# A change to a kernel

A Trainium2 kernel in raw Bass. Each change is traced through the code before it is run; then its result is given, and at the end why.

## The inputs

The reference program's inputs, by name, type and shape:

~~~text
L0_attn_a_x: float32 [16, 256, 128]
L0_attn_a_w_in: float32 [384, 128]
L0_attn_a_b_in: float32 [384]
L0_attn_a_w_out: float32 [128, 128]
L0_attn_a_b_out: float32 [128]
L0_attn_b_W_x: float32 [128, 96]
L0_attn_b_W_dt: float32 [64, 128]
L0_attn_b_b_dt: float32 [128]
L0_attn_b_A_log: float32 [128, 16]
L0_attn_b_D: float32 [128]
L0_attn_b_W_out: float32 [128, 128]
L0_attn_b_b_out: float32 [128]
L0_ffn_gate_w: float32 [128, 8]
L0_ffn_w1: float32 [8, 128, 512]
L0_ffn_w2: float32 [8, 512, 128]
~~~

## The kernel

This version passes the check below. Parts that the changes do not touch are left out, as marked.

~~~python
from contextlib import ExitStack
import concourse.bass as bass
from concourse import mybir
P = 128
F32 = mybir.dt.float32
BF16 = mybir.dt.bfloat16
F32R = mybir.dt.float32r
U32 = mybir.dt.uint32
ALU = mybir.AluOpType
ACT = mybir.ActivationFunctionType
AX = mybir.AxisListType
LN_EPS = 1e-5
SCAN_EPS = 1e-12
class Progress:
    def __init__(self, sem, events):
        self.sem, self.events, self.told = sem, events, 0
    def at(self, event, b):
        return self.sem, b * len(self.events) + (self.events.index(event) + 1)
    def done(self, event):
# ... lines 20 to 26 stand in the diff
    H = 16
    DH = D // H
    E, _, FF = w1.shape
    FC = FF // P
    R = W_dt.shape[0]
    N = A_logT.shape[0] // D
    SCALE = float(DH) ** -0.5
    assert D == P and T == 2 and FC == 4 and E == 8 and N == 16
# ... lines 35 to 40 stand in the diff
    ctx = ExitStack()
    with ctx:
        def sb(name, shape, dt=F32):
            return ctx.enter_context(nc.sbuf_tensor(name, shape, dt))
        def bank(name):
            return ctx.enter_context(nc.psum_tensor(name, [P, 512], F32))
        def sem(name):
            return ctx.enter_context(nc.semaphore(name))
        ident = sb("ident", [P, P])
        upto = sb("upto", [P, P])
        after = sb("after", [P, P])
# ... lines 52 to 64 stand in the diff
        wx_s = sb("wx_s", [P, R + 2 * N])
        wdt_s = sb("wdt_s", [R, P])
        bdt_s = sb("bdt_s", [P, P])
        Abc = sb("Abc", [P, N * D])
        D_s = sb("D_s", [P, P])
        wout_s = sb("wout_s", [P, P])
# ... lines 71 to 76 left out
        xin = sb("xin", [P, T, P])
# ... lines 78 to 81 left out
        a_st = sb("a_st", [P, T, 6])
        a_mv = sb("a_mv", [P, T, 2])
        a_lv = sb("a_lv", [P, T])
# ... lines 85 to 100 stand in the diff
        s_lv = sb("s_lv", [P, T])
        s_rs = sb("s_rs", [P, T])
        u_s = sb("u_s", [P, T, P])
        uT = sb("uT", [P, L])
        dlrT = sb("dlrT", [R, L])
# ... lines 106 to 113 stand in the diff
        Ea = sb("Ea", [P, T, N * D])
        rr = sb("rr", [P, T, N * D])
# ... lines 116 to 123 stand in the diff
        p_lv = sb("p_lv", [P, T])
        p_rs = sb("p_rs", [P, T])
        p_xn = sb("p_xn", [P, T, P])
        p_xnT = sb("p_xnT", [P, L])
# ... lines 128 to 138 left out
        xs = sb("xs", [P, T, E, P])
        xsT_h = sb("xsT_h", [P, E, L], F32R)
        xsT_l = sb("xsT_l", [P, E, L], F32R)
        hid_h = sb("hid_h", [P, 2, FC, L], F32R)
        hid_l = sb("hid_l", [P, 2, FC, L], F32R)
        accT = sb("accT", [P, L])
# ... lines 145 to 148 left out
        sc = [bank(f"sc_bank{n}") for n in range(NSC)]
        ma = bank("mix_bank")
        mp = bank("prep_bank")
        w_attn, w_scan, w_gate, w_w1, w_w2 = (sem(f"w_{n}") for n in ("attn", "scan", "gate", "w1", "w2"))
        c_pool, c_dve, c_act = sem("const_pool"), sem("const_dve"), sem("const_act")
# ... lines 154 to 163 stand in the diff
                                              "X1", "P4", "X2", "P5", "X3", "P6", "X4", "y0", "P7", "X5", "X6", "X7", "y", "yD", "x3"])
        scan_act = Progress(sem("scan_act"), ["ln", "rstd", "uT", "dlr", "bc", "exp", "log", "R", "E0"]
                            + [f"{w}{k - (w != 'E')}" for k in range(1, CHUNKS) for w in "ELr"] + [f"L{CHUNKS - 1}", f"r{CHUNKS - 1}", "yT"])
        scan_pe = Progress(sem("scan_pe"), ["uT", "xdbl", "dpre", "R"] + [f"S{k}" for k in chunks] + ["yT", "out"])
        scan_pool = Progress(sem("scan_pool"), [f"arg{k}" for k in chunks] + ["uD", "xb"])
        prep_dve, prep_act, prep_pe, prep_pool, exp_pe, exp_act, exp_dve, fin_pe, fin_act, fin_dve = ({} for _ in range(10))
        for ly in (1, 2):
            prep_dve[ly] = Progress(sem(f"prep{ly}_dve"), ["st0", "stats0", "stats1", "xn0", "xn", "lg", "top0", "top1", "topi",
                                                           "diff", "sum", "rec", "w", "hot", "hotw", "comb"]
                                    + [f"xs{r}" for r in range(E // 2)])
            prep_act[ly] = Progress(sem(f"prep{ly}_act"), ["ln", "rstd", "xnT", "texp"] + [f"xs{r}" for r in range(E // 2)])
            prep_pe[ly] = Progress(sem(f"prep{ly}_pe"), ["xnT", "lg"] + [f"xs{r}" for r in range(E // 2)])
            prep_pool[ly] = Progress(sem(f"prep{ly}_pool"), ["xs0", "xs1"])
            exp_pe[ly] = Progress(sem(f"exp{ly}_pe"), [f"h{e}{w}" for e in range(E) for w in range(2)] + ["sum"])
            exp_act[ly] = Progress(sem(f"exp{ly}_act"), [f"h{e}{w}" for e in range(E) for w in range(2)])
            exp_dve[ly] = Progress(sem(f"exp{ly}_dve"), [f"h{e}{w}" for e in range(E) for w in range(2)])
            fin_pe[ly] = Progress(sem(f"fin{ly}_pe"), ["t"])
            fin_act[ly] = Progress(sem(f"fin{ly}_act"), ["acc"])
            fin_dve[ly] = Progress(sem(f"fin{ly}_dve"), ["x"])
        def has(b):
            return not isinstance(b, int) or 0 <= b < NSEQ
        def wait_latest(eng, *uses):
            for progress, event, b in uses:
                if has(b):
                    eng.wait_ge(*progress.at(event, b))
                    return
# ... lines 190 to 196 stand in the diff
                phase2(i)
            for i in range(4):
                step(i)
            with eng.Fori(4, NSEQ - 1) as i:
                step(i)
            for i in range(NSEQ - 1, NSEQ + 3):
# ... lines 203 to 215 stand in the diff
        @block.sync
        def _(sp):
            def load_x(b):
                if not isinstance(b, int) or b > 0:
                    sp.wait_ge(*attn_pool.at("xb", b - 1))
                sp.dma_start(xin[:], x_v[b]).then_inc(s_xin, 16)
            def store(b):
# ... lines 223 to 229 stand in the diff
            sp.dma_start(gate_s[:], gate_w).then_inc(w_gate, 16)
            sp.dma_start(w1_s.rearrange("p (e f) -> p e f", e=E), w1.rearrange("e d f -> d e f")).then_inc(w_w1, 16)
            sp.dma_start(w2_s.rearrange("p (e k d) -> p e k d", e=E, k=FC),
# ... lines 233 to 243 left out
                phase1(i)
                phase2(i)
            for i in range(NSEQ - 1, NSEQ + 3):
# ... lines 247 to 253 stand in the diff
            for dst, src in ((wx_s, W_x), (wdt_s, W_dt), (wout_s, W_out)):
                pool.dma_start(dst[:], src).then_inc(w_scan, 16)
            for dst, src in ((bdt_s, b_dt), (Abc, A_logT), (D_s, D_skip), (bout_s, b_out2)):
                pool.dma_start(dst[:], src.partition_broadcast(P)).then_inc(w_scan, 16)
            pool.memset(ident[:], 0.0).then_inc(c_pool, 1)
            pool.memset(upto[:], 1.0).then_inc(c_pool, 1)
            pool.memset(after[:], 1.0).then_inc(c_pool, 1)
            pool.memset(ones[:], 1.0).then_inc(c_pool, 1)
# ... lines 262 to 266 left out
            pool.affine_select(out=ident[:], in_=ident[:], compare_op=ALU.not_equal, fill=1.0, base=0,
# ... lines 268 to 272 left out
            pool.wait_ge(w_attn, W_ATTN)
            pool.wait_ge(w_scan, W_SCAN)
            def attn_residual(b):
# ... lines 276 to 288 stand in the diff
            def scan_rest(b):
                pool.wait_ge(*scan_dve.at("u", b))
                wait_latest(pool, (scan_dve, "x3", b - 1))
                pool.tensor_tensor(uD[:], u_s[:], D_s[:].unsqueeze(1).broadcast_to([P, T, P]),
                                   ALU.mult).then_inc(*scan_pool.done("uD"))
                pool.tensor_tensor(xb2[:], x2[:], bout_s[:].unsqueeze(1).broadcast_to([P, T, P]),
                                   ALU.add).then_inc(*scan_pool.done("xb"))
            def prep_scale(ly, b, c):
                pool.wait_ge(*prep_dve[ly].at("comb", b))
                if c == 0:
                    if ly == 2:
                        wait_latest(pool, (prep_pe[1], f"xs{E // 2 - 1}", b + 1), (prep_pe[2], f"xs{E // 2 - 1}", b - 1))
                    else:
                        wait_latest(pool, (prep_pe[2], f"xs{E // 2 - 1}", b - 2), (prep_pe[1], f"xs{E // 2 - 1}", b - 1))
                pool.tensor_tensor(xs[:, c], p_xn[:, c].unsqueeze(1).broadcast_to([P, E, P]),
# ... lines 304 to 327 left out
        def _(act):
# ... lines 329 to 331 left out
            act.activation(Abc[:], Abc[:], ACT.Exp).then_inc(c_act, 1)
            act.wait_ge(w_w1, 16)
            act.activation(w1_h[:], w1_s, ACT.Copy).then_inc(c_act, 1)
            act.wait_ge(w_w2, 16)
            act.activation(w2_h[:], w2_s, ACT.Copy).then_inc(c_act, 1)
            def rstd(progress, dve, b, mv, lv, rs):
                act.wait_ge(*dve.at("stats1", b))
                act.activation(lv[:], mv[:, :, 1], ACT.Ln, bias=ln_eps[:]).then_inc(*progress.done("ln"))
                act.wait_ge(*progress.at("ln", b))
                act.activation(rs[:], lv[:], ACT.Exp, scale=-0.5).then_inc(*progress.done("rstd"))
# ... lines 342 to 352 stand in the diff
                act.activation(probs[:, r % NSC, 1], sc[r % NSC][:, L:2 * L], ACT.Exp, bias=nmx[:, c, h + 1:h + 2],
# ... lines 354 to 360 stand in the diff
            def scan_xdbl(b):
                act.wait_ge(*scan_pe.at("xdbl", b))
                act.activation(dlrT[:], ma[0:R, 0:L], ACT.Copy).then_inc(*scan_act.done("dlr"))
                act.activation(bc[:], ma[:, L:L + T * 2 * N].rearrange("p (c n) -> p c n", c=T),
# ... lines 365 to 373 stand in the diff
                               ACT.Copy).then_inc(*scan_act.done("R"))
            def scan_E(b, k):
                c, s, _ = quarter(k)
                act.wait_ge(*scan_pool.at(f"arg{k}", b))
                act.activation(Ea[:, c, s], Ea[:, c, s], ACT.Exp).then_inc(*scan_act.done(f"E{k}"))
            def scan_L(b, k):
                c, s, _ = quarter(k)
                act.wait_ge(*scan_act.at(f"E{k}", b))
                if k == 0:
                    wait_latest(act, (scan_dve, f"X{CHUNKS - 1}", b - 1))
                act.activation(rr[:, c, s], Ea[:, c, s], ACT.Ln, bias=scan_eps[:]).then_inc(*scan_act.done(f"L{k}"))
            def scan_r(b, k):
                c, s, _ = quarter(k)
                act.wait_ge(*scan_act.at(f"L{k}", b))
                act.activation(rr[:, c, s], rr[:, c, s], ACT.Exp, scale=-1.0).then_inc(*scan_act.done(f"r{k}"))
            def scan_exps(b, k):
                if k < CHUNKS:
                    scan_E(b, k)
                if k > 0:
                    scan_L(b, k - 1)
# ... lines 394 to 400 stand in the diff
            def prep_texp(ly, b):
                act.wait_ge(*prep_dve[ly].at("diff", b))
                act.activation(texp[:], tdiff[:], ACT.Exp).then_inc(*prep_act[ly].done("texp"))
            def prep_xsT(ly, b, r):
                act.wait_ge(*prep_pe[ly].at(f"xs{r}", b))
                wait_latest(act, *((exp_pe[l], f"h{2 * r + 1}1", n) for l, n in previous_pass(ly, b)))
                act.activation(xsT_h[:, 2 * r:2 * r + 2, :], round_bank(r)[:].rearrange("p (e t) -> p e t", e=2),
                               ACT.Copy).then_inc(*prep_act[ly].done(f"xs{r}"))
            def fin_acc(ly, b):
                act.wait_ge(*exp_pe[ly].at("sum", b))
                act.activation(accT[:], acc[:, 0:L], ACT.Copy).then_inc(*fin_act[ly].done("acc"))
# ... lines 412 to 415 left out
            def phase1(i):
                for half in range(HALVES + 1):
# ... lines 418 to 421 left out
                    if half <= 1 and has(i - 2):
                        scan_exps(i - 2, 7 + half)
                    if half == 0 and has(i):
# ... lines 425 to 432 stand in the diff
                        rstd(prep_act[2], prep_dve[2], i - 2, p_mv, p_lv, p_rs)
                    if half == 8 and has(i - 2):
                        prep_xnT(2, i - 2)
# ... lines 436 to 439 left out
                    if has(i):
                        for r in attn_rounds(half - 1):
                            attn_exp(i, r)
                    if half % 2 == 0 and half < HALVES and has(i - 1):
                        hidden(1, i - 1, half // 2, 0)
            def phase2(i):
                for half in range(HALVES + 1):
# ... lines 447 to 470 left out
                    if 9 <= half < HALVES and has(i - 1):
                        scan_exps(i - 1, half - 9)
                    if half == 15 and has(i + 1):
                        rstd(attn_act, attn_dve, i + 1, a_mv, a_lv, a_rs)
                    if half % 2 == 0 and half < HALVES and has(i - 2):
                        hidden(2, i - 2, half // 2, 0)
            run(act, phase1, phase2)
# ... lines 478 to 491 stand in the diff
            dve.wait_ge(c_act, 3)
            dve.tensor_tensor(w2_l[:], w2_s, w2_h[:].bitcast(F32), ALU.subtract).then_inc(c_dve, 1)
            def stats(progress, b, src, st, mv):
                dve.bn_stats(st[:, 0, :], src[:, 0, :])
                dve.bn_stats(st[:, 1, :], src[:, 1, :]).then_inc(*progress.done("st0"))
                dve.wait_ge(*progress.at("st0", b))
                dve.memset(tick[:], 0.0)
                dve.bn_aggr(mv[:, 0, :], st[:, 0, :]).then_inc(*progress.done("stats0"))
                dve.bn_aggr(mv[:, 1, :], st[:, 1, :]).then_inc(*progress.done("stats1"))
            def normalise(progress, act_progress, b, src, mv, rs, dst, events):
                dve.wait_ge(*act_progress.at("rstd", b))
                for c in range(T):
                    dve.tensor_scalar(dst[:, c, :], src[:, c, :], mv[:, c, 0:1], rs[:, c:c + 1], ALU.subtract,
                                      ALU.mult).then_inc(*progress.done(events[c]))
            def attn_stats(b):
                dve.wait_ge(s_xin, 16 * (b + 1))
# ... lines 508 to 524 stand in the diff
            def attn_out(b):
                dve.wait_ge(*attn_act.at(f"exp{ROUNDS - 1}", b))
                dve.reciprocal(rz[:], Z[:]).then_inc(*attn_dve.done("rz"))
# ... lines 528 to 534 stand in the diff
                dve.wait_ge(*attn_pe.at("out", b))
                wait_latest(dve, (fin_dve[1], "x", b - 1))
                dve.wait_ge(*attn_pool.at("xb", b))
                dve.tensor_tensor(x1[:], mp[:, 0:T * P].rearrange("p (c d) -> p c d", c=T), xb1[:],
                                  ALU.add).then_inc(*attn_dve.done("x1"))
            def scan_stats(b):
                dve.wait_ge(*fin_dve[1].at("x", b))
                stats(scan_dve, b, x2, s_st, s_mv)
            def scan_norm(b):
                normalise(scan_dve, scan_act, b, x2, s_mv, s_rs, u_s, ("u0", "u"))
            def scan_dpre(b):
                dve.wait_ge(*scan_pe.at("dpre", b))
                dve.tensor_tensor(dpre[:], ma[:, 0:T * P].rearrange("p (c d) -> p c d", c=T),
                                  bdt_s[:].unsqueeze(1).broadcast_to([P, T, P]), ALU.add).then_inc(*scan_dve.done("dpre"))
                dve.wait_ge(*scan_dve.at("dpre", b))
                dve.scalar_tensor_tensor(out=dneg[:], in0=dpre[:], scalar=-1.0, in1=dpre[:], op0=ALU.mult,
# ... lines 551 to 557 stand in the diff
            def scan_inputs(b, k):
                c, _, states = quarter(k)
                dve.wait_ge(*scan_act.at(f"E{k}", b))
                if k == 0:
                    dve.wait_ge(*scan_dve.at("du", b))
                for n in states:
                    s = slice(n * D, (n + 1) * D)
                    last = dve.scalar_tensor_tensor(out=Pb[:, c, s], in0=Ea[:, c, s], scalar=bc[:, c, n:n + 1],
                                                    in1=du[:, c, :], op0=ALU.mult, op1=ALU.mult)
                last.then_inc(*scan_dve.done(f"P{k}"))
            def scan_weigh(b, k):
                c, _, states = quarter(k)
                dve.wait_ge(*scan_pe.at(f"S{k}", b))
                dve.wait_ge(*scan_act.at(f"r{k}", b))
                for n in states:
                    s = slice(n * D, (n + 1) * D)
                    last = dve.scalar_tensor_tensor(out=Ea[:, c, s], in0=sc[k % NSC][:, (n % 4) * D:(n % 4 + 1) * D],
                                                    scalar=bc[:, c, N + n:N + n + 1], in1=rr[:, c, s], op0=ALU.mult, op1=ALU.mult)
                last.then_inc(*scan_dve.done(f"X{k}"))
            def scan_y(b, c):
                dve.wait_ge(*scan_dve.at(f"X{4 * c + 3}", b))
                dve.tensor_reduce(y_s[:, c, :], Ea[:, c].rearrange("p (n d) -> p d n", n=N), AX.X,
                                  ALU.add).then_inc(*scan_dve.done("y" if c else "y0"))
# ... lines 581 to 587 stand in the diff
                dve.wait_ge(*scan_pool.at("xb", b))
                dve.tensor_tensor(x3[:], mp[:, 0:T * P].rearrange("p (c d) -> p c d", c=T), xb2[:],
                                  ALU.add).then_inc(*scan_dve.done("x3"))
            def prep_stats(ly, b):
                src = x1 if ly == 1 else x3
                dve.wait_ge(*(attn_dve.at("x1", b) if ly == 1 else scan_dve.at("x3", b)))
                stats(prep_dve[ly], b, src, p_st, p_mv)
            def prep_norm(ly, b):
                src = x1 if ly == 1 else x3
# ... lines 597 to 600 left out
                normalise(prep_dve[ly], prep_act[ly], b, src, p_mv, p_rs, p_xn, ("xn0", "xn"))
# ... lines 602 to 615 left out
            def prep_weights(ly, b):
# ... lines 617 to 623 left out
                for c in range(T):
                    last = dve.tensor_tensor(hot[:, c], topi[:, c, 0:2].unsqueeze(2).broadcast_to([P, 2, E]),
# ... lines 626 to 633 left out
            def fin_add(ly, b):
                dve.wait_ge(*fin_pe[ly].at("t", b))
                src, dst = (x1, x2) if ly == 1 else (x3, xo)
# ... lines 637 to 647 left out
            def hidden(ly, b, e, w):
                dve.wait_ge(*exp_act[ly].at(f"h{e}{w}", b))
                k = slice(2 * w, 2 * w + 2)
                dve.scalar_tensor_tensor(out=hid_l[:, e % 2, k, :], in0=hb[w][:].rearrange("p (k t) -> p k t", k=2), scalar=0.0,
                                         in1=hid_h[:, e % 2, k, :].bitcast(F32), op0=ALU.max,
                                         op1=ALU.subtract).then_inc(*exp_dve[ly].done(f"h{e}{w}"))
            def phase1(i):
                for half in range(HALVES + 1):
# ... lines 656 to 661 left out
                        scan_inputs(i - 2, 7)
                    if half < 3 and has(i - 2):
# ... lines 664 to 672 stand in the diff
                        scan_skip(i - 2)
                    if half == 6 and has(i - 2):
# ... lines 675 to 682 left out
                    if has(i):
                        for r in attn_rounds(half):
                            attn_max(i, r)
                    if half % 2 == 0 and half < HALVES and has(i - 1):
# ... lines 687 to 730 left out
        def _(pe):
            pe.wait_ge(c_pool, 6 + E + 3)
            pe.wait_ge(w_attn, W_ATTN)
            pe.wait_ge(w_scan, W_SCAN)
            pe.wait_ge(w_gate, 16)
            def transposes(dst, src, progress, event):
                for c in range(T):
                    last = pe.transpose(dst[:, c * P:(c + 1) * P], src[:, c, :], ident[:])
                last.then_inc(*progress.done(event))
            def token_products(dst, srcT, w, progress, event):
                for c in range(T):
                    last = pe.matmul(dst[:, c * P:(c + 1) * P], srcT[:, c * P:(c + 1) * P], w[:], start=True, stop=True)
                last.then_inc(*progress.done(event))
            def attn_xnT(b):
# ... lines 745 to 778 stand in the diff
                transposes(ma, u_s, scan_pe, "uT")
            def scan_xdbl(b):
                pe.wait_ge(*scan_act.at("uT", b))
                pe.matmul(ma[0:R, 0:L], wx_s[:, 0:R], uT[:], start=True, stop=True)
                for c in range(T):
                    o = L + c * 2 * N
                    last = pe.matmul(ma[:, o:o + 2 * N], uT[:, c * P:(c + 1) * P], wx_s[:, R:R + 2 * N], start=True, stop=True)
                last.then_inc(*scan_pe.done("xdbl"))
            def scan_dpre(b):
                pe.wait_ge(*scan_act.at("bc", b))
                token_products(ma, dlrT, wdt_s, scan_pe, "dpre")
            def scan_R(b):
                pe.wait_ge(*scan_dve.at("delta", b))
                pe.matmul(ma[:, 0:P], after[:], delta[:, 0, :], start=True, stop=False)
                pe.matmul(ma[:, 0:P], ones[:], delta[:, 1, :], start=False, stop=True)
                pe.matmul(ma[:, P:2 * P], after[:], delta[:, 1, :], start=True, stop=True).then_inc(*scan_pe.done("R"))
            def scan_sums(b, k):
                c, s, _ = quarter(k)
                pe.wait_ge(*scan_dve.at(f"P{k}", b))
                if k >= NSC:
                    pe.wait_ge(*scan_dve.at(f"X{k - NSC}", b))
                else:
                    wait_latest(pe, (attn_act, f"exp{last_round[k]}", b + 1), (scan_dve, f"X{last_chunk[k]}", b - 1))
                if c == 1:
# ... lines 803 to 814 stand in the diff
            def prep_logits(ly, b):
                pe.wait_ge(*prep_act[ly].at("xnT", b))
                for c in range(T):
                    last = pe.matmul(mp[:, L + c * E:L + (c + 1) * E], p_xnT[:, c * P:(c + 1) * P], gate_s[:], start=True, stop=True)
                last.then_inc(*prep_pe[ly].done("lg"))
            def prep_xsT(ly, b, r):
                if r == 0:
                    pe.wait_ge(*prep_dve[ly].at("lg", b))
                    pe.wait_ge(*prep_pool[ly].at("xs1", b))
                elif r == 1 and ly == 2:
                    wait_latest(pe, (attn_dve, "v", b + 2), (scan_act, "R", b))
                elif r == 1:
                    wait_latest(pe, (scan_act, "R", b - 1), (attn_act, "oT", b))
                else:
                    pe.wait_ge(*prep_dve[ly].at(f"xs{r - 2}", b))
                for e in range(2):
                    for c in range(T):
                        o = (e * T + c) * P
                        last = pe.transpose(round_bank(r)[:, o:o + P], xs[:, c, 2 * r + e, :], ident[:])
                last.then_inc(*prep_pe[ly].done(f"xs{r}"))
            def fin_t(ly, b):
# ... lines 836 to 841 left out
                for c in range(T):
                    last = pe.transpose(mp[:, c * P:(c + 1) * P], accT[:, c * P:(c + 1) * P], ident[:])
                last.then_inc(*fin_pe[ly].done("t"))
            def expert_up(ly, b, e):
                if e % 2 == 0:
                    pe.wait_ge(*prep_dve[ly].at(f"xs{e // 2}", b))
                for w in range(2):
# ... lines 849 to 852 left out
                    for k in range(2):
                        f = slice(e * FF + (2 * w + k) * P, e * FF + (2 * w + k + 1) * P)
                        for wt, xt in ((w1_h, xsT_h), (w1_l, xsT_h), (w1_h, xsT_l)):
                            last = pe.matmul(hb[w][:, k * L:(k + 1) * L], wt[:, f], xt[:, e, :], start=(wt is w1_h and xt is xsT_h),
                                             stop=(xt is xsT_l))
                    last.then_inc(*exp_pe[ly].done(f"h{e}{w}"))
            def expert_down(ly, b, e):
                if e == 0:
                    wait_latest(pe, *((fin_act[l], "acc", n) for l, n in previous_pass(ly, b)))
                for ready, wt, ht in ((exp_act, w2_h, hid_h), (exp_act, w2_l, hid_h), (exp_dve, w2_h, hid_l)):
                    for k in range(FC):
                        if k % 2 == 0:
                            pe.wait_ge(*ready[ly].at(f"h{e}{k // 2}", b))
                        f = slice((e * FC + k) * P, (e * FC + k + 1) * P)
                        last = pe.matmul(acc[:, 0:L], wt[:, f], ht[:, e % 2, k, :], start=(e == 0 and k == 0 and ready is exp_act and wt is w2_h),
                                         stop=(e == E - 1 and k == FC - 1 and ht is hid_l))
                if e == E - 1:
                    last.then_inc(*exp_pe[ly].done("sum"))
            def experts(ly, b, half):
                if half % 2 == 0:
                    expert_up(ly, b, half // 2)
                elif half > 1:
# ... lines 875 to 881 stand in the diff
                    if half == 1 and has(i - 3):
# ... lines 883 to 891 stand in the diff
                    if half == 6 and has(i - 2):
                        scan_proj(i - 2)
# ... lines 894 to 899 left out
                    if has(i):
                        for r in attn_rounds(half):
# ... lines 902 to 908 left out
            def phase2(i):
# ... lines 910 to 934 left out
                if has(i - 2):
                    expert_down(2, i - 2, E - 1)
# ... lines 937 to 943 stand in the diff
    import concourse.bacc as _bacc
    from concourse import mybir as _mybir
    from concourse.bass_utils import run_bass_kernel_spmd as _run
    a = {k: _np.asarray(v) for k, v in inputs.items()}
    D = a["L0_attn_a_x"].shape[-1]
# ... lines 949 to 958 stand in the diff
        "W_out": a["L0_attn_b_W_out"], "b_out": a["L0_attn_b_b_out"],
        "gate_w": a["L0_ffn_gate_w"], "w1": a["L0_ffn_w1"], "w2": a["L0_ffn_w2"],
# ... lines 961 to 963 left out
    for name in _DRAM:
        v = _np.ascontiguousarray(host[name])
        arrays[f"in_{name}"] = v
        args.append(nc.dram_tensor(f"in_{name}", v.shape, _mybir.dt.from_np(v.dtype), kind="ExternalInput").ap())
    shape = a["L0_attn_a_x"].shape
    args.append(nc.dram_tensor("out_0", shape, F32, kind="ExternalOutput").ap())
    moe_hybrid_kernel(nc, *args)
    r = _run(nc, [arrays], core_ids=[0])
    return r.results[0]["out_0"]
~~~

## The check

Each version is built for the chip and then run in the instruction-level simulator with its race detector on. The run must end, and the outputs must be finite and agree with the reference within bounds. A version can fail by a data race, a semaphore race, a deadlock, NaN or inf, wrong values, a read of memory that it has not written, or a refusal by the build. The simulator fills memory that was never written with NaN and refuses most reads of bytes that still belong to an earlier tile. The race detector takes semaphore waits and drains, with what follows from them, as order. Queue order serves between TensorE's matmuls and transposes, except in the row-tile case below; on another engine it does not order a compute instruction's write after an earlier compute instruction's read, whatever the distance. It also counts as data races, when nothing orders them, two engines on one PSUM bank and 32-partition quadrant, reads included; two matmuls from different row tiles of one tiling mode into one bank and quadrant; and two Pool instructions in which different Q7 cores both read or both write the same 16 partitions, the cores being counted from each operand's start partition. A wait on an engine's compute instruction covers its earlier compute instructions. Most reads of SBUF or PSUM bytes last written under another tensor's name are refused, padding included.

## Change 1, to the kernel above

~~~diff
--- before.py
+++ after.py
@@ -20,7 +20,7 @@
         assert self.events[self.told % len(self.events)] == event, (event, self.events[self.told % len(self.events)])
         self.told += 1
         return self.sem, 1
-def moe_hybrid_kernel(nc, x, wqT, wkT, wvT, b_qk, b_v, woT, b_o, W_x, W_dt, b_dt, A_logT, D_skip, W_out, b_out2,
+def moe_hybrid_kernel(nc, x, wqkT, wvT, b_qk, b_v, woT, b_o, W_x, W_dt, b_dt, A_logT, D_skip, W_out, b_out2,
                       gate_w, w1, w2, out):
     NSEQ, L, D = x.shape
     T = L // P
@@ -35,6 +35,8 @@
     HALVES = 2 * E
     NSC = 3
     ROUNDS = T * H // 2
+    HG = 4
+    LOW_COPY = (2, 1)
     CHUNKS = T * N * D // 512
     x_v = x.rearrange("b (c p) d -> b p c d", p=P)
     out_v = out.rearrange("b (c p) d -> b p c d", p=P)
@@ -52,13 +54,13 @@
         ones = sb("ones", [P, P])
         iota8 = sb("iota8", [P, E])
         tick = sb("tick", [P, 1])
-        head_mask = sb("head_mask", [P, 4])
+        copy_rows = sb("copy_rows", [P, 4])
         ln_eps = sb("ln_eps", [P, 1])
         scan_eps = sb("scan_eps", [P, 1])
-        wq_s = sb("wq_s", [P, P])
-        wk_s = sb("wk_s", [P, P])
+        wqk_s = sb("wqk_s", [P, HG, 2, P])
         wv_s = sb("wv_s", [P, P])
-        bqk_s = sb("bqk_s", [P, 2])
+        bqk_s = sb("bqk_s", [P, HG, 2])
+        bqk_m = sb("bqk_m", [P, HG, 2])
         bv_s = sb("bv_s", [P, P])
         wo_s = sb("wo_s", [P, P])
         bo_s = sb("bo_s", [P, P])
@@ -85,16 +87,13 @@
         a_rs = sb("a_rs", [P, T])
         a_xn = sb("a_xn", [P, T, P])
         a_xnT = sb("a_xnT", [P, L])
-        q4 = sb("q4", [P, 4, L])
-        kT = sb("kT", [P, L])
+        qk = sb("qk", [P, HG, 2, L], F32R)
         v_s = sb("v_s", [P, T, P])
         nmx = sb("nmx", [P, T, H])
         Z = sb("Z", [P, T, H])
         rz = sb("rz", [P, T, H])
         attsum = sb("attsum", [P, T, H])
         probs = sb("probs", [P, NSC, 2, L], BF16)
-        o_s = sb("o_s", [P, T, P])
-        oT = sb("oT", [P, L])
         xb1 = sb("xb1", [P, T, P])
         s_st = sb("s_st", [P, T, 6])
         s_mv = sb("s_mv", [P, T, 2])
@@ -106,8 +105,6 @@
         bc = sb("bc", [P, T, 2 * N])
         dpre = sb("dpre", [P, T, P])
         dneg = sb("dneg", [P, T, P])
-        dexp = sb("dexp", [P, T, P])
-        dlog = sb("dlog", [P, T, P])
         delta = sb("delta", [P, T, P])
         du = sb("du", [P, T, P])
         Rs = sb("Rs", [P, T, P])
@@ -116,8 +113,6 @@
         Pb = sb("Pb", [P, T, N * D])
         y_s = sb("y_s", [P, T, P])
         uD = sb("uD", [P, T, P])
-        yD = sb("yD", [P, T, P])
-        yT = sb("yT", [P, L])
         xb2 = sb("xb2", [P, T, P])
         p_st = sb("p_st", [P, T, 6])
         p_mv = sb("p_mv", [P, T, 2])
@@ -154,10 +149,29 @@
         s_xin = sem("xin_loaded")
         s_out = sem("out_stored")
         rounds = range(ROUNDS)
-        attn_dve = Progress(sem("attn_dve"), ["st0", "stats0", "stats1", "xn0", "xn", "q", "v"] + [f"max{r}" for r in rounds]
+        GROUP_HALVES = range(1, 1 + HG)
+        V_HALF = 5
+        ROUND_HALVES = range(3, 15)
+        def attn_rounds(half):
+            if half not in ROUND_HALVES:
+                return range(0)
+            n, k = len(ROUND_HALVES), half - ROUND_HALVES[0]
+            return range(k * ROUNDS // n, (k + 1) * ROUNDS // n)
+        def in_halves(group, v, score, later=0):
+            events = []
+            for half in range(HALVES + 1):
+                if half in GROUP_HALVES:
+                    events.append(f"{group}{half - 1}")
+                if half == V_HALF and v:
+                    events.append(v)
+                events += [f"{score}{r}" for r in attn_rounds(half - later)]
+            return events
+        def round_heads(r):
+            return r // (ROUNDS // HG), (r // T) % 2 * 2, r % T
+        attn_dve = Progress(sem("attn_dve"), ["st0", "stats0", "stats1", "xn0", "xn"] + in_halves("qk", "v", "max")
                             + ["rz", "attsum", "o", "x1"])
-        attn_act = Progress(sem("attn_act"), ["ln", "rstd", "xnT", "k"] + [f"exp{r}" for r in rounds] + ["oT"])
-        attn_pe = Progress(sem("attn_pe"), ["xnT", "qk", "v"] + [f"score{r}" for r in rounds] + ["oT", "out"])
+        attn_act = Progress(sem("attn_act"), ["ln", "rstd", "xnT"] + in_halves("qk", None, "exp", 1) + ["oT"])
+        attn_pe = Progress(sem("attn_pe"), ["xnT"] + in_halves("qk", "v", "score") + ["oT", "out"])
         attn_pool = Progress(sem("attn_pool"), ["xb"])
         chunks = range(CHUNKS)
         scan_dve = Progress(sem("scan_dve"), ["st0", "stats0", "stats1", "u0", "u", "dpre", "dneg", "delta", "du", "P0", "P1", "P2", "X0", "P3",
@@ -190,7 +204,6 @@
         def previous_pass(ly, b):
             return ((2, b - 2), (1, b - 1)) if ly == 1 else ((1, b + 1), (2, b - 1))
         PREP_ROUNDS = {13: 0, 14: 1, 15: 2, 16: 3}
-        ROUND_HALVES = range(3, 15)
         def run(eng, phase1, phase2):
             def step(i):
                 phase1(i)
@@ -203,13 +216,10 @@
                 step(i)
         last_round = [max(r for r in rounds if r % NSC == n) for n in range(NSC)]
         last_chunk = [max(k for k in chunks if k % NSC == n) for n in range(NSC)]
-        def attn_rounds(half):
-            if half not in ROUND_HALVES:
-                return range(0)
-            n, k = len(ROUND_HALVES), half - ROUND_HALVES[0]
-            return range(k * ROUNDS // n, (k + 1) * ROUNDS // n)
         def round_bank(r):
             return (mp, ma)[r % 2]
+        def qk_bank(g):
+            return (ma, mp)[g % 2]
         def quarter(k):
             return k // 4, slice((k % 4) * 512, (k % 4 + 1) * 512), range((k % 4) * 4, (k % 4) * 4 + 4)
         block = ctx.enter_context(nc.Block())
@@ -223,7 +233,7 @@
                 sp.wait_ge(*fin_dve[2].at("x", b))
                 sp.dma_start(out_v[b], xo[:]).then_inc(s_out, 16)
             load_x(0)
-            for dst, src in ((wq_s, wqT), (wk_s, wkT), (wv_s, wvT), (bqk_s, b_qk), (wo_s, woT)):
+            for dst, src in ((wqk_s, wqkT), (wv_s, wvT), (bqk_s, b_qk), (wo_s, woT)):
                 sp.dma_start(dst[:], src).then_inc(w_attn, 16)
             for dst, src in ((bv_s, b_v), (bo_s, b_o)):
                 sp.dma_start(dst[:], src.partition_broadcast(P)).then_inc(w_attn, 16)
@@ -247,7 +257,7 @@
                 phase1(i)
                 phase2(i)
             sp.wait_ge(s_out, 16 * NSEQ)
-        W_ATTN = 16 * 7
+        W_ATTN = 16 * 6
         W_SCAN = 16 * 7
         @block.gpsimd
         def _(pool):
@@ -276,13 +286,13 @@
                 pool.wait_ge(s_xin, 16 * (b + 1))
                 wait_latest(pool, (attn_dve, "x1", b - 1))
                 pool.wait_ge(*attn_dve.at("xn", b))
-                pool.tensor_tensor(xb1[:], xin[:], bo_s[:].unsqueeze(1).broadcast_to([P, T, P]),
+                pool.tensor_tensor(xb1[:], xin[:], bv_s[:].unsqueeze(1).broadcast_to([P, T, P]),
                                    ALU.add).then_inc(*attn_pool.done("xb"))
             def scan_exponents(b, k):
                 c, s, _ = quarter(k)
                 if k == 0:
                     pool.wait_ge(*scan_act.at("R", b))
-                    pool.wait_ge(c_dve, 2)
+                    pool.wait_ge(c_dve, 6)
                     wait_latest(pool, (scan_dve, "y", b - 1))
                 pool.tensor_tensor(Ea[:, c, s].rearrange("p (n d) -> p n d", d=D), Rs[:, c].unsqueeze(1).broadcast_to([P, 4, D]),
                                    Abc[:, s].rearrange("p (n d) -> p n d", d=D), ALU.mult).then_inc(*scan_pool.done(f"arg{k}"))
@@ -342,11 +352,17 @@
             def attn_xnT(b):
                 act.wait_ge(*attn_pe.at("xnT", b))
                 act.activation(a_xnT[:], ma[:, 0:L], ACT.Copy).then_inc(*attn_act.done("xnT"))
-            def attn_k(b):
-                act.wait_ge(*attn_dve.at("q", b))
-                act.activation(kT[:], ma[:, L:2 * L], ACT.Identity, bias=bqk_s[:, 1:2]).then_inc(*attn_act.done("k"))
+            def attn_qk(b, g):
+                act.wait_ge(*attn_pe.at(f"qk{g}", b))
+                if g == 0:
+                    act.wait_ge(c_dve, 5)
+                for n in range(2):
+                    last = act.activation(qk[:, g, n, :], qk_bank(g)[:, n * L:(n + 1) * L], ACT.Identity, bias=bqk_m[:, g, n:n + 1],
+                                          scale=copy_rows[:, LOW_COPY[n]:LOW_COPY[n] + 1])
+                last.then_inc(*attn_act.done(f"qk{g}"))
             def attn_exp(b, r):
-                c, h = r // (H // 2), 2 * (r % (H // 2))
+                g, j, c = round_heads(r)
+                h = g * HG + j
                 act.wait_ge(*attn_dve.at(f"max{r}", b))
                 act.activation(probs[:, r % NSC, 0], sc[r % NSC][:, 0:L], ACT.Exp, bias=nmx[:, c, h:h + 1],
                                accum_out=Z[:, c, h:h + 1])
@@ -354,7 +370,7 @@
                                accum_out=Z[:, c, h + 1:h + 2]).then_inc(*attn_act.done(f"exp{r}"))
             def attn_oT(b):
                 act.wait_ge(*attn_pe.at("oT", b))
-                act.activation(oT[:], ma[:, 0:L], ACT.Copy).then_inc(*attn_act.done("oT"))
+                act.activation(a_xnT[:], ma[:, 0:L], ACT.Copy).then_inc(*attn_act.done("oT"))
             def scan_uT(b):
                 act.wait_ge(*scan_pe.at("uT", b))
                 act.activation(uT[:], ma[:, 0:L], ACT.Copy).then_inc(*scan_act.done("uT"))
@@ -365,9 +381,9 @@
                                ACT.Copy).then_inc(*scan_act.done("bc"))
             def scan_softplus(b):
                 act.wait_ge(*scan_dve.at("dneg", b))
-                act.activation(dexp[:], dneg[:], ACT.Exp).then_inc(*scan_act.done("exp"))
+                act.activation(dneg[:], dneg[:], ACT.Exp).then_inc(*scan_act.done("exp"))
                 act.wait_ge(*scan_act.at("exp", b))
-                act.activation(dlog[:], dexp[:], ACT.Ln, bias=ones[:, 0:1]).then_inc(*scan_act.done("log"))
+                act.activation(dneg[:], dneg[:], ACT.Ln, bias=ones[:, 0:1]).then_inc(*scan_act.done("log"))
             def scan_R(b):
                 act.wait_ge(*scan_pe.at("R", b))
                 act.activation(Rs[:], ma[:, 0:T * P].rearrange("p (c d) -> p c d", c=T),
@@ -394,7 +410,7 @@
                     scan_r(b, k - 1)
             def scan_yT(b):
                 act.wait_ge(*scan_pe.at("yT", b))
-                act.activation(yT[:], mp[:, 0:L], ACT.Copy).then_inc(*scan_act.done("yT"))
+                act.activation(uT[:], mp[:, 0:L], ACT.Copy).then_inc(*scan_act.done("yT"))
             def prep_xnT(ly, b):
                 act.wait_ge(*prep_pe[ly].at("xnT", b))
                 act.activation(p_xnT[:], mp[:, 0:L], ACT.Copy).then_inc(*prep_act[ly].done("xnT"))
@@ -425,8 +441,8 @@
                         if isinstance(i, int) and i == 0:
                             rstd(attn_act, attn_dve, 0, a_mv, a_lv, a_rs)
                         attn_xnT(i)
-                    if half == 2 and has(i):
-                        attn_k(i)
+                    if half in GROUP_HALVES and has(i):
+                        attn_qk(i, half - 1)
                     if half == 5 and has(i - 2):
                         scan_yT(i - 2)
                     if half == 7 and has(i - 2):
@@ -478,14 +494,18 @@
         @block.vector
         def _(dve):
             dve.wait_ge(c_pool, 6 + E + 3)
-            dve.tensor_reduce(head_mask[:], ident[:].rearrange("p (g j d) -> p j g d", j=4, d=DH), AX.XY,
+            dve.tensor_reduce(copy_rows[:], ident[:].rearrange("p (j r d) -> p r j d", j=HG, d=DH), AX.XY,
                               ALU.add).then_inc(c_dve, 1)
+            dve.wait_ge(w_attn, W_ATTN)
+            dve.tensor_scalar(wqk_s[:, :, 0, :], wqk_s[:, :, 0, :], SCALE, None, ALU.mult).then_inc(c_dve, 1)
+            dve.tensor_scalar(bqk_s[:, :, 0], bqk_s[:, :, 0], SCALE, None, ALU.mult).then_inc(c_dve, 1)
+            dve.wait_ge(c_dve, 3)
+            for n in range(2):
+                r = LOW_COPY[n]
+                dve.tensor_scalar(bqk_m[:, :, n], bqk_s[:, :, n], copy_rows[:, r:r + 1], None, ALU.mult).then_inc(c_dve, 1)
             dve.wait_ge(c_act, 1)
             dve.tensor_scalar(Abc[:], Abc[:], -1.0, None, ALU.mult).then_inc(c_dve, 1)
-            dve.wait_ge(c_dve, 1)
-            dve.tensor_scalar(head_mask[:], head_mask[:], SCALE, None, ALU.mult).then_inc(c_dve, 1)
-            dve.wait_ge(c_dve, 3)
-            dve.wait_ge(w_attn, W_ATTN)
+            dve.wait_ge(c_dve, 6)
             dve.wait_ge(w_scan, W_SCAN)
             dve.wait_ge(c_act, 2)
             dve.tensor_tensor(w1_l[:], w1_s, w1_h[:].bitcast(F32), ALU.subtract).then_inc(c_dve, 1)
@@ -508,17 +528,20 @@
                 stats(attn_dve, b, xin, a_st, a_mv)
             def attn_norm(b):
                 normalise(attn_dve, attn_act, b, xin, a_mv, a_rs, a_xn, ("xn0", "xn"))
-            def attn_q(b):
-                dve.wait_ge(*attn_pe.at("qk", b))
-                for j in range(4):
-                    last = dve.tensor_scalar(q4[:, j, :], ma[:, 0:L], bqk_s[:, 0:1], head_mask[:, j:j + 1], ALU.add, ALU.mult)
-                last.then_inc(*attn_dve.done("q"))
+            def attn_qk(b, g):
+                dve.wait_ge(*attn_act.at(f"qk{g}", b))
+                for n in range(2):
+                    last = dve.scalar_tensor_tensor(out=qk[:, g, n, :], in0=qk_bank(g)[:, n * L:(n + 1) * L],
+                                                    scalar=bqk_s[:, g, n:n + 1], in1=qk[:, g, n, :].bitcast(F32), op0=ALU.add,
+                                                    op1=ALU.subtract)
+                last.then_inc(*attn_dve.done(f"qk{g}"))
             def attn_v(b):
                 dve.wait_ge(*attn_pe.at("v", b))
                 dve.tensor_tensor(v_s[:], ma[:, 0:T * P].rearrange("p (c d) -> p c d", c=T),
                                   bv_s[:].unsqueeze(1).broadcast_to([P, T, P]), ALU.add).then_inc(*attn_dve.done("v"))
             def attn_max(b, r):
-                c, h = r // (H // 2), 2 * (r % (H // 2))
+                g, j, c = round_heads(r)
+                h = g * HG + j
                 dve.wait_ge(*attn_pe.at(f"score{r}", b))
                 dve.tensor_reduce(nmx[:, c, h:h + 2], sc[r % NSC][:].rearrange("p (h m) -> p h m", h=2), AX.X, ALU.max,
                                   negate=True).then_inc(*attn_dve.done(f"max{r}"))
@@ -528,7 +551,7 @@
                 dve.wait_ge(*attn_dve.at("rz", b))
                 dve.tensor_tensor(attsum[:], Z[:], rz[:], ALU.mult).then_inc(*attn_dve.done("attsum"))
                 dve.wait_ge(*attn_dve.at("attsum", b))
-                dve.tensor_tensor(o_s[:].rearrange("p c (h d) -> p (c h) d", d=DH), v_s[:].rearrange("p c (h d) -> p (c h) d", d=DH),
+                dve.tensor_tensor(v_s[:].rearrange("p c (h d) -> p (c h) d", d=DH), v_s[:].rearrange("p c (h d) -> p (c h) d", d=DH),
                                   attsum[:].rearrange("p c h -> p (c h)").unsqueeze(2).broadcast_to([P, T * H, DH]),
                                   ALU.mult).then_inc(*attn_dve.done("o"))
             def attn_add(b):
@@ -551,7 +574,7 @@
                                          op1=ALU.min).then_inc(*scan_dve.done("dneg"))
             def scan_delta(b):
                 dve.wait_ge(*scan_act.at("log", b))
-                dve.scalar_tensor_tensor(out=delta[:], in0=dpre[:], scalar=0.0, in1=dlog[:], op0=ALU.max,
+                dve.scalar_tensor_tensor(out=delta[:], in0=dpre[:], scalar=0.0, in1=dneg[:], op0=ALU.max,
                                          op1=ALU.add).then_inc(*scan_dve.done("delta"))
                 dve.wait_ge(*scan_dve.at("delta", b))
                 dve.tensor_tensor(du[:], delta[:], u_s[:], ALU.mult).then_inc(*scan_dve.done("du"))
@@ -581,7 +604,7 @@
             def scan_skip(b):
                 dve.wait_ge(*scan_pool.at("uD", b))
                 dve.wait_ge(*scan_dve.at("y", b))
-                dve.tensor_tensor(yD[:], y_s[:], uD[:], ALU.add).then_inc(*scan_dve.done("yD"))
+                dve.tensor_tensor(y_s[:], y_s[:], uD[:], ALU.add).then_inc(*scan_dve.done("yD"))
             def scan_add(b):
                 dve.wait_ge(*scan_pe.at("out", b))
                 wait_latest(dve, (fin_dve[2], "x", b - 1))
@@ -664,9 +687,9 @@
                         scan_weigh(i - 2, 5 + half)
                     if half == 1 and has(i - 3):
                         fin_add(2, i - 3)
-                    if half == 1 and has(i):
-                        attn_q(i)
-                    if half == 3 and has(i):
+                    if half in GROUP_HALVES and has(i):
+                        attn_qk(i, half - 1)
+                    if half == V_HALF and has(i):
                         attn_v(i)
                     if half == 3 and has(i - 2):
                         scan_y(i - 2, 1)
@@ -745,34 +768,40 @@
                 wait_latest(pe, (prep_dve[1], f"xs{E // 2 - 1}", b - 1))
                 pe.wait_ge(*attn_dve.at("xn", b))
                 transposes(ma, a_xn, attn_pe, "xnT")
-            def attn_qk(b):
-                pe.wait_ge(*attn_act.at("xnT", b))
-                pe.matmul(ma[:, 0:L], wq_s[:], a_xnT[:], start=True, stop=True)
-                pe.matmul(ma[:, L:2 * L], wk_s[:], a_xnT[:], start=True, stop=True).then_inc(*attn_pe.done("qk"))
+            def attn_qk(b, g):
+                if g == 0:
+                    pe.wait_ge(*attn_act.at("xnT", b))
+                elif g == 1:
+                    wait_latest(pe, (fin_dve[2], "x", b - 3), (prep_dve[1], f"xs{E // 2 - 2}", b - 1))
+                else:
+                    pe.wait_ge(*attn_dve.at(f"qk{g - 2}", b))
+                for n in range(2):
+                    last = pe.matmul(qk_bank(g)[:, n * L:(n + 1) * L], wqk_s[:, g, n, :], a_xnT[:], start=True, stop=True)
+                last.then_inc(*attn_pe.done(f"qk{g}"))
             def attn_v(b):
-                pe.wait_ge(*attn_act.at("k", b))
+                pe.wait_ge(*attn_dve.at(f"qk{HG - 2}", b))
                 token_products(ma, a_xnT, wv_s, attn_pe, "v")
             def attn_score(b, r):
-                c, h = r // (H // 2), 2 * (r % (H // 2))
-                if r == 0:
-                    pe.wait_ge(*attn_act.at("k", b))
+                g, j, c = round_heads(r)
+                if r % (ROUNDS // HG) == 0:
+                    pe.wait_ge(*attn_dve.at(f"qk{g}", b))
                 if r >= NSC:
                     pe.wait_ge(*attn_act.at(f"exp{r - NSC}", b))
                 else:
                     wait_latest(pe, (scan_dve, f"X{last_chunk[r]}", b - 2), (attn_act, f"exp{last_round[r]}", b - 1))
-                g = slice(32 * (h // 4), 32 * (h // 4) + 32)
                 for n in range(2):
-                    last = pe.matmul(sc[r % NSC][:, n * L:(n + 1) * L], q4[g, h % 4 + n, c * P:(c + 1) * P], kT[g, :],
+                    rows = slice(32 * (j + n), 32 * (j + n) + 3 * DH)
+                    last = pe.matmul(sc[r % NSC][:, n * L:(n + 1) * L], qk[rows, g, 0, c * P:(c + 1) * P], qk[rows, g, 1, :],
                                      start=True, stop=True)
                 last.then_inc(*attn_pe.done(f"score{r}"))
             def attn_oT(b):
                 wait_latest(pe, (prep_dve[2], f"xs{E // 2 - 1}", b - 2), (attn_dve, "v", b))
                 pe.wait_ge(*attn_dve.at("o", b))
-                transposes(ma, o_s, attn_pe, "oT")
+                transposes(ma, v_s, attn_pe, "oT")
             def attn_proj(b):
                 wait_latest(pe, (fin_dve[1], "x", b - 1))
                 pe.wait_ge(*attn_act.at("oT", b))
-                token_products(mp, oT, wo_s, attn_pe, "out")
+                token_products(mp, a_xnT, wo_s, attn_pe, "out")
             def scan_uT(b):
                 wait_latest(pe, (attn_act, "oT", b + 1), (prep_dve[2], f"xs{E // 2 - 1}", b - 1))
                 pe.wait_ge(*scan_dve.at("u", b))
@@ -803,12 +832,13 @@
                     pe.matmul(sc[k % NSC][:], ones[:], Pb[:, 0, s], start=True, stop=False)
                 pe.matmul(sc[k % NSC][:], upto[:], Pb[:, c, s], start=(c == 0), stop=True).then_inc(*scan_pe.done(f"S{k}"))
             def scan_yT(b):
-                wait_latest(pe, (fin_dve[2], "x", b - 1), (prep_dve[1], f"xs{E // 2 - 2}", b + 1))
+                wait_latest(pe, (attn_dve, f"qk{HG - 1}", b + 2), (fin_dve[2], "x", b - 1),
+                            (prep_dve[1], f"xs{E // 2 - 2}", b + 1))
                 pe.wait_ge(*scan_dve.at("yD", b))
-                transposes(mp, yD, scan_pe, "yT")
+                transposes(mp, y_s, scan_pe, "yT")
             def scan_proj(b):
                 pe.wait_ge(*scan_act.at("yT", b))
-                token_products(mp, yT, wout_s, scan_pe, "out")
+                token_products(mp, uT, wout_s, scan_pe, "out")
             def prep_xnT(ly, b):
                 pe.wait_ge(*prep_dve[ly].at("xn", b))
                 transposes(mp, p_xn, prep_pe[ly], "xnT")
@@ -875,7 +905,7 @@
                     expert_down(ly, b, half // 2 - 1)
             def phase1(i):
                 if isinstance(i, int) and i == 1:
-                    pe.wait_ge(c_dve, 5)
+                    pe.wait_ge(c_dve, 8)
                 for half in range(HALVES):
                     if half < 2 and has(i - 2):
                         scan_sums(i - 2, 6 + half)
@@ -883,9 +913,9 @@
                         fin_t(2, i - 3)
                     if half == 0 and has(i):
                         attn_xnT(i)
-                    if half == 1 and has(i):
-                        attn_qk(i)
-                    if half == 3 and has(i):
+                    if half in GROUP_HALVES and has(i):
+                        attn_qk(i, half - 1)
+                    if half == V_HALF and has(i):
                         attn_v(i)
                     if half == 5 and has(i - 2):
                         scan_yT(i - 2)
@@ -937,7 +967,7 @@
                 if has(i):
                     prep_xsT(1, i, E // 2 - 1)
             run(pe, phase1, phase2)
-_DRAM = ["x", "wqT", "wkT", "wvT", "b_qk", "b_v", "woT", "b_o", "W_x", "W_dt", "b_dt", "A_logT", "D", "W_out", "b_out",
+_DRAM = ["x", "wqkT", "wvT", "b_qk", "b_v", "woT", "b_o", "W_x", "W_dt", "b_dt", "A_logT", "D", "W_out", "b_out",
          "gate_w", "w1", "w2"]
 def kernel(**inputs):
     import numpy as _np
@@ -949,10 +979,18 @@
     H = 16
     w_in = a["L0_attn_a_w_in"].reshape(H, 3, D // H, D)
     b_in = a["L0_attn_a_b_in"].reshape(H, 3, D // H)
+    def head_rows(w):
+        dh = D // H
+        g = w.reshape(4, 4, 2, dh, w.shape[-1]).transpose(0, 2, 1, 3, 4)
+        rows = _np.zeros(g.shape[:3] + (4 * dh, w.shape[-1]), w.dtype)
+        for copy in range(3):
+            rows[:, :, :, copy * dh:(copy + 1) * dh] = g
+        return rows
     host = {
         "x": a["L0_attn_a_x"],
-        "wqT": w_in[:, 0].reshape(D, D).T, "wkT": w_in[:, 1].reshape(D, D).T, "wvT": w_in[:, 2].reshape(D, D).T,
-        "b_qk": b_in[:, 0:2].transpose(0, 2, 1).reshape(D, 2), "b_v": b_in[:, 2].reshape(D),
+        "wqkT": head_rows(w_in[:, 0:2]).transpose(4, 0, 1, 2, 3).reshape(D, 4, 2, D),
+        "wvT": w_in[:, 2].reshape(D, D).T,
+        "b_qk": head_rows(b_in[:, 0:2, :, None])[..., 0].transpose(2, 3, 0, 1).reshape(D, 4, 2), "b_v": b_in[:, 2].reshape(D),
         "woT": a["L0_attn_a_w_out"].T, "b_o": a["L0_attn_a_b_out"],
         "W_x": a["L0_attn_b_W_x"], "W_dt": a["L0_attn_b_W_dt"], "b_dt": a["L0_attn_b_b_dt"],
         "A_logT": a["L0_attn_b_A_log"].T.reshape(-1), "D": a["L0_attn_b_D"],
~~~

### Trace

1. Hunks in order.
   - Signature: wqT and wkT merge into wqkT.
   - Constants: HG=4 and LOW_COPY=(2,1).
   - Buffers: copy_rows, wqk_s, bqk_m and qk (F32R) are new, and bqk_s becomes [P,4,2]. head_mask, wq_s, wk_s, q4, kT, o_s, oT, dexp, dlog, yD and yT go.
   - Event lists: built by in_halves. Helpers round_heads and qk_bank are added; attn_rounds moves up.
   - Loads: five become four, and W_ATTN becomes 16*6.
   - Pool: attn_residual reads bv_s; the c_dve wait becomes 6.
   - ACT: attn_qk replaces attn_k; oT goes to a_xnT, softplus works in dneg, yT goes to uT.
   - DVE: constants redone, attn_qk replaces attn_q, and o, yD and delta reuse buffers.
   - PE: attn_qk per group in ma/mp, scores from qk, changed waits in attn_v and scan_yT, c_dve wait 8.
   - Host: head_rows builds three copies per head plus a zero block.

2. Semaphore totals. The sync loads are wqk, wv, bqk, wo, bv and bo, six in all, so 96 = `16 * 6`. For c_dve: copy_rows 1, wqk scale 2, bqk scale 3, bqk_m 4 and 5, Abc 6, w1_l 7, w2_l 8. ACT's 5, Pool's 6 and PE's 8 match these. `dve.wait_ge(c_dve, 3)` precedes the reads of the scaled bqk_s and copy_rows. PE's first use of scaled wqk_s follows DVE's "xn" through `pe.wait_ge(*attn_dve.at("xn", b))`, which covers the earlier scaling.

3. Event order. With HALVES=16, attn_rounds gives 12 halves for 16 rounds: half 3 gives round 0, half 4 gives 1, half 5 gives 2 and 3, half 6 gives 4. On DVE: qk0 at half 1, qk1 at 2, qk2 then max0 at 3, qk3 then max1 at 4, v then max2 and max3 at 5. in_halves emits exactly this. On ACT, exp trails by one half through `attn_rounds(half - 1)`, and later=1 matches. On PE, qk, v and score follow the same halves. The assertion in done() is satisfied by the printed order.

4. Split arithmetic. head_rows puts head g*4+j at rows 32j, copies 0 to 2 of eight rows each. copy_rows[p,r] is 1 where (p//8)%4 == r. ACT writes the rounded value on the low-copy rows and zero elsewhere. DVE then writes (psum + bias) minus that. So q is (high, high, low) and k is (high, low, high); 24 rows sum qh·kh + qh·kl + ql·kh. SCALE lies on q's weight and bias only. The intended product comes out, and the fourth block is not read.

5. Banks of the groups. Does group 2 overwrite ma while group 0 is read? `pe.wait_ge(*attn_dve.at(f"qk{g - 2}", b))` closes it, since DVE itself waited for ACT. Group 1 takes mp after fin_dve[2] x of b-3, which is the fin_add at half 1. v waits for qk2, the last ma user. scan_yT's first candidate, qk3 of b+2, covers mp. The x wait of b-3 has its fallback when b-3 is absent.

6. Reused buffers. a_xnT is overwritten by oT: ACT waits for PE's "oT", which follows v and all the qk products on PE, so reads are complete. v_s in place waits on attsum; PE's oT then waits on "o". For the next v, attn_v on DVE waits for PE's "v" of b+1, which comes after oT of b. uT reused for yT: the last uT reader is xdbl, far before yT on PE. dneg in place: the Ln waits on "exp", delta on "log". y_s in place waits on "y" and uD; PE's transpose then waits on yD. These orders hold.

7. Score matmuls. `rows = slice(32 * (j + n), 32 * (j + n) + 3 * DH)` with DH=8. For r=0, round_heads gives (0, 0, 0): n=0 uses partitions 0:24 and n=1 uses 32:56. Start partitions 0 and 32 are legal, K=24. Outputs are sc[0][:, 0:256] and sc[0][:, 256:512], each 128 partitions by 256 fp32, hence one 2 KiB bank and all four quadrants.

   Could queue order serve? The removed code used `g = slice(32 * (h // 4), ...)` for both heads of the pair, one row tile. Now the pair sits on row tiles 0 and 1. The Trainium skill's page "PSUM — Partial Sum Buffer" states that different row tiles may not write the same bank at the same time and that software must order them; measured, two such writes into one bank and quadrant raise a collision. Between n=0 and n=1 there is no wait; only the second carries `.then_inc(*attn_pe.done(f"score{r}"))`. Both have 32-row tiles and 128 output columns, so one tiling mode. Disjoint columns do not help, since the rule is by bank and quadrant.

8. Other trips. For r=2, (0, 2, 0) gives rows 64:88 and 96:120 in sc[2], again two row tiles. r=15 gives (3, 2, 1), rows 64 and 96 in sc[0]. Every round has the pair. Between rounds on one bank, `pe.wait_ge(*attn_act.at(f"exp{r - NSC}", b))` does order them.

9. The Pool residual. `pool.tensor_tensor(xb1[:], xin[:], bv_s[:]...` replaces bo_s. attn_add adds wo's product to xb1, so x1 receives b_v instead of b_o, while attn_v already adds b_v. bo_s is still loaded, and no printed line folds b_o elsewhere. If the two biases differ, x1 and all after it are wrong. Whether the input biases differ is not visible.

10. Weighing. Two faults stand. The row-tile pair in one bank is present at score round 0 of sequence 0, on every schedule, since no wait separates the pair and queue order is excluded across row tiles. The bias fault yields finite wrong values, seen only when outputs are compared after the run. The forecast is a PSUM data race met first, with wrong values as the next most likely result.

Verdict before the run: it fails with a data race (chance of passing: 3 in 100).

### Result

The version failed with a data race.

~~~text
PsumBankConflict: PSUM bank conflict (core 0): PE WRITE(sc_bank0) and the earlier PE WRITE(sc_bank0) both use PSUM bank 3, partitions 0-31, and nothing orders them: the earlier instruction is PE instruction #9 and engine PE is only synchronized with PE instructions through #4. PSUM collision: two Tensor Engine matmuls from different row tiles (stationary operands at SBUF partitions 0 and 32, tiling mode 32x128) write the same PSUM bank quadrant (partitions 0-127 and 0-127) without ordering. The PE array runs different row tiles of one tiling mode concurrently; on trn2 this is NRT error 1004 (PSUM_COLLISION) at 4 or more fp32 columns per matmul and silently wrong sums at 1-2 columns.
Prior Instruction I-4468 :  PE Matmult wait:S[attn_dve]>=6 out=[dt.float32@sc_bank0_set:[[512, 128], [1, 256]]] in=[dt.float32r@qk_set+256:[[2048, 24], [1, 256]], dt.float32r@qk_set:[[2048, 24], [1, 128]]] start_tensor_calc=True stop_tensor_calc=True tile_size=(32, 128) tile_position=(0, 0) 
Current Instruction I-4469 :  PE Matmult out=[dt.float32@sc_bank0_set+256:[[512, 128], [1, 256]]] in=[dt.float32r@qk_set+65792:[[2048, 24], [1, 256]], dt.float32r@qk_set+65536:[[2048, 24], [1, 128]]] start_tensor_calc=True stop_tensor_calc=True tile_size=(32, 128) tile_position=(32, 0)  update:S[attn_pe]++1
~~~

## Trying a fix

Step 7 found it: I-4468 and I-4469 are round 0's n=0 and n=1, at partitions 0 and 32, both writing sc_bank0. One round needs one row tile, so the repair pairs both token blocks of one head. Step 9's `bv_s` slip is mended too.

~~~diff
--- before.py
+++ after.py
@@ -90,5 +90,5 @@
         qk = sb("qk", [P, HG, 2, L], F32R)
         v_s = sb("v_s", [P, T, P])
-        nmx = sb("nmx", [P, T, H])
+        nmx = sb("nmx", [P, H, T])
         Z = sb("Z", [P, T, H])
         rz = sb("rz", [P, T, H])
@@ -168,5 +168,5 @@
             return events
         def round_heads(r):
-            return r // (ROUNDS // HG), (r // T) % 2 * 2, r % T
+            return divmod(r, ROUNDS // HG)
         attn_dve = Progress(sem("attn_dve"), ["st0", "stats0", "stats1", "xn0", "xn"] + in_halves("qk", "v", "max")
                             + ["rz", "attsum", "o", "x1"])
@@ -287,5 +287,5 @@
                 wait_latest(pool, (attn_dve, "x1", b - 1))
                 pool.wait_ge(*attn_dve.at("xn", b))
-                pool.tensor_tensor(xb1[:], xin[:], bv_s[:].unsqueeze(1).broadcast_to([P, T, P]),
+                pool.tensor_tensor(xb1[:], xin[:], bo_s[:].unsqueeze(1).broadcast_to([P, T, P]),
                                    ALU.add).then_inc(*attn_pool.done("xb"))
             def scan_exponents(b, k):
@@ -362,11 +362,11 @@
                 last.then_inc(*attn_act.done(f"qk{g}"))
             def attn_exp(b, r):
-                g, j, c = round_heads(r)
+                g, j = round_heads(r)
                 h = g * HG + j
                 act.wait_ge(*attn_dve.at(f"max{r}", b))
-                act.activation(probs[:, r % NSC, 0], sc[r % NSC][:, 0:L], ACT.Exp, bias=nmx[:, c, h:h + 1],
-                               accum_out=Z[:, c, h:h + 1])
-                act.activation(probs[:, r % NSC, 1], sc[r % NSC][:, L:2 * L], ACT.Exp, bias=nmx[:, c, h + 1:h + 2],
-                               accum_out=Z[:, c, h + 1:h + 2]).then_inc(*attn_act.done(f"exp{r}"))
+                act.activation(probs[:, r % NSC, 0], sc[r % NSC][:, 0:L], ACT.Exp, bias=nmx[:, h, 0:1],
+                               accum_out=Z[:, 0, h:h + 1])
+                act.activation(probs[:, r % NSC, 1], sc[r % NSC][:, L:2 * L], ACT.Exp, bias=nmx[:, h, 1:2],
+                               accum_out=Z[:, 1, h:h + 1]).then_inc(*attn_act.done(f"exp{r}"))
             def attn_oT(b):
                 act.wait_ge(*attn_pe.at("oT", b))
@@ -541,8 +541,8 @@
                                   bv_s[:].unsqueeze(1).broadcast_to([P, T, P]), ALU.add).then_inc(*attn_dve.done("v"))
             def attn_max(b, r):
-                g, j, c = round_heads(r)
+                g, j = round_heads(r)
                 h = g * HG + j
                 dve.wait_ge(*attn_pe.at(f"score{r}", b))
-                dve.tensor_reduce(nmx[:, c, h:h + 2], sc[r % NSC][:].rearrange("p (h m) -> p h m", h=2), AX.X, ALU.max,
+                dve.tensor_reduce(nmx[:, h, :], sc[r % NSC][:].rearrange("p (c m) -> p c m", c=T), AX.X, ALU.max,
                                   negate=True).then_inc(*attn_dve.done(f"max{r}"))
             def attn_out(b):
@@ -783,5 +783,6 @@
                 token_products(ma, a_xnT, wv_s, attn_pe, "v")
             def attn_score(b, r):
-                g, j, c = round_heads(r)
+                g, j = round_heads(r)
+                rows = slice(32 * j, 32 * j + 3 * DH)
                 if r % (ROUNDS // HG) == 0:
                     pe.wait_ge(*attn_dve.at(f"qk{g}", b))
@@ -791,6 +792,5 @@
                     wait_latest(pe, (scan_dve, f"X{last_chunk[r]}", b - 2), (attn_act, f"exp{last_round[r]}", b - 1))
                 for n in range(2):
-                    rows = slice(32 * (j + n), 32 * (j + n) + 3 * DH)
-                    last = pe.matmul(sc[r % NSC][:, n * L:(n + 1) * L], qk[rows, g, 0, c * P:(c + 1) * P], qk[rows, g, 1, :],
+                    last = pe.matmul(sc[r % NSC][:, n * L:(n + 1) * L], qk[rows, g, 0, n * P:(n + 1) * P], qk[rows, g, 1, :],
                                      start=True, stop=True)
                 last.then_inc(*attn_pe.done(f"score{r}"))
~~~

Each of the 16 rounds now takes one head on one row tile, with token blocks 0 and 1 in the bank's halves; queue order serves between them. Rounds sharing a bank stay ordered by `exp{r - NSC}`. Event names, counts and group boundaries are unchanged, and `nmx` keeps its size. The new indexing of `nmx` and `Z` is the main risk, with a later fault hidden by the early stop; both look small. Chance of passing: 88 in 100.

The patched version passed the check.

The run confirms that the patched version has no unordered pair of row tiles left in a score bank; it was not run on a chip. The patch cures the fault and keeps the three-copy layout. It gives up the pairing of two heads in a round. A wait between the two matmuls, on a new event, would also do. The `bo_s` and `nmx` hunks were not tested alone, so neither is proven necessary.

## Why change 1 failed

The deciding rule is on the Trainium skill's page "PSUM — Partial Sum Buffer": different row tiles of one tiling mode must not write one bank and quadrant unordered, and queue order does not separate them. Before the change, `g = slice(32 * (h // 4), 32 * (h // 4) + 32)` kept both heads of a round in one row tile. A chip would be harmed: the page measures error 1004 at 4 or more columns, and here there are 256.

The trace in hindsight. The forecast was right, and step 7 decided it. Steps 8 and 9 hold as well: every round had the pair, and `attn_residual` read `bv_s` in place of `bo_s`. The patched version restores `bo_s`. The race ended the first run, so whether that bias alone would have failed the check was not run.

To carry over. When a change lays out matmul operands at new start partitions, check that matmuls of one tiling mode that write the same PSUM bank and quadrant with no wait or explicit drain to order them start in the same row tile; disjoint columns and queue order do not protect them.
